# A change to a kernel

A Trainium2 kernel in raw Bass. Each change is traced through the code before it is run; then its result is given, and at the end why.

## The inputs

From the reference program:

~~~python
kernel_name = 'mk_adj_preln_d2_adj_512_702b9b'
_drawn_inputs = setup_inputs
def setup_inputs(seed: int = 0):
    np.random.seed(seed)
    _w = jnp.asarray
    def _rec_inputs():
        import jax
        import jax.numpy as jnp
        _gk = jax.random.key(seed)
        x = -0.0002928 + 1 * jax.random.normal(jax.random.fold_in(_gk, 1), (4096, 512), jnp.float32)
        _w = (1.0 + jnp.arange(4096, dtype=jnp.float32)) ** -0.5
        _w = _w / _w.mean()
        _pij = jnp.clip(0.00195312 * _w[:, None] * _w[None, :], 0.0, 1.0)
        _a = jax.random.uniform(jax.random.fold_in(_gk, 2), (4096, 4096)) < _pij
        _af = _a.astype(jnp.float32)
        adj = _af
        return x, adj
    x, adj = _rec_inputs()
    def _L0_gnn_setup():
        import jax, jax.numpy as jnp
        import numpy as np
        N = 8192
        D_IN = 512
        D_OUT = 512
        NEG_BIG = -9000000000000000.0
        key = jax.random.key(seed)
        kx, ka, kw, kb, kn, ke = jax.random.split(key, 6)
        x = jax.random.normal(kx, (N, D_IN), dtype=jnp.float32)
        adj = (jax.random.uniform(ka, (N, N)) > 0.9).astype(jnp.float32)
        stdv = 1.0 / np.sqrt(D_OUT)
        weight = jax.random.uniform(kw, (D_IN, D_OUT), minval=-stdv, maxval=stdv, dtype=jnp.float32)
        bias = jax.random.uniform(kb, (D_OUT,), minval=-stdv, maxval=stdv, dtype=jnp.float32)
        node_w = jax.random.uniform(kn, (D_IN, 1), minval=-1.0, maxval=1.0, dtype=jnp.float32)
        stdv_e = 1.0 / np.sqrt(D_IN)
        edge_w = jax.random.uniform(ke, (D_IN, D_IN), minval=-stdv_e, maxval=stdv_e, dtype=jnp.float32)
        return {'x': x, 'adj': adj, 'weight': weight, 'bias': bias, 'node_w': node_w, 'edge_w': edge_w}
    _L0_gnn_all = _L0_gnn_setup()
    _L0_gnn_in = {k: v for k, v in _L0_gnn_all.items() if k in ('weight', 'bias', 'node_w', 'edge_w', )}
    del _L0_gnn_all
    def _L1_gnn_setup():
        import jax, jax.numpy as jnp
        import numpy as np
        key = jax.random.key(seed)
        k1, k2, k3 = jax.random.split(key, 3)
        N, D_in, D_out = (8192, 512, 512)
        features = jax.random.normal(k1, (N, D_in), dtype=jnp.float32)
        adj = jax.random.uniform(k2, (N, N), dtype=jnp.float32)
        limit = float(np.sqrt(6.0 / (D_in + D_out)))
        weight = jax.random.uniform(k3, (D_in, D_out), dtype=jnp.float32, minval=-limit, maxval=limit)
        return {'features': features, 'adj': adj, 'weight': weight}
    _L1_gnn_all = _L1_gnn_setup()
    _L1_gnn_in = {k: v for k, v in _L1_gnn_all.items() if k in ('weight', )}
    del _L1_gnn_all
    return {
        "x": x,
        "adj": adj,
        "L0_gnn_weight": _L0_gnn_in["weight"],
        "L0_gnn_bias": _L0_gnn_in["bias"],
        "L0_gnn_node_w": _L0_gnn_in["node_w"],
        "L0_gnn_edge_w": _L0_gnn_in["edge_w"],
        "L1_gnn_weight": _L1_gnn_in["weight"],
    }
def setup_inputs(seed=0):
    import zlib
    import numpy as np
    out = dict(_drawn_inputs(seed))
    spreads = {}
    factors = {'L0_gnn_weight': 29.767, 'L0_gnn_node_w': 28.863, 'L0_gnn_edge_w': 35.327}
    for name, (base, spread) in spreads.items():
        noise = np.random.default_rng([zlib.crc32(name.encode()), seed]).standard_normal(out[name].shape)
        drawn = base * np.exp(spread * noise) if base else spread * noise
        out[name] = jnp.asarray(drawn.astype(out[name].dtype))
    for name, factor in factors.items():
        out[name] = (out[name] * factor).astype(out[name].dtype)
    return out
~~~

## The kernel

This version passes the check below. Parts that the changes do not touch are left out, as marked.

~~~python
from contextlib import ExitStack
import concourse.bass as bass
from concourse import mybir
import numpy as np
P = 128
N, D = 4096, 512
TILES = N // P
KD = D // P
CW = 512
CHUNKS = N // CW
BPC = CW // P
GT = 4
GROUPS = TILES // GT
EPS = 1e-5
NEG_BIG = -9000000000000000.0
H_SCALE = 64.0
W_SCALE = 64.0
G_SCALE = 8.0
S_SCALE = 16.0
P_SCALE = 256.0
Y_SCALE = 64.0
# ... lines 22 to 25 left out
class Row:
    def __init__(self, R, s, par):
        self.R, self.s, self.par = R, s, par
        self.tile = s * 2 + (SUPER * R + par)
        self.last = isinstance(s, int) and self.tile == TILES - 1
# ... lines 31 to 47 left out
def wait_from(engine, semaphore, value):
    if isinstance(value, int) and value <= 0:
        return
    engine.wait_ge(semaphore, value)
def build_program(nc, x, adj, weight, bias, node_w, edge_w, weight1, out):
    f32, f16 = mybir.dt.float32, mybir.dt.float16
    ALU, ACT, AX = mybir.AluOpType, mybir.ActivationFunctionType, mybir.AxisListType
    adj_16_dram = nc.dram_tensor("adj_16_scratch", (TILES, P, 2 * N), f16, kind="Internal").ap()[:, :, 0:N]
    y_dram = nc.dram_tensor("y_scratch", (TILES, P, 2, D), f16, kind="Internal").ap()
    scores_dram = nc.dram_tensor("scores_scratch", (TILES, P, N), f32, kind="Internal").ap()
    x1_dram = nc.dram_tensor("x1_scratch", (TILES, P, D), f32, kind="Internal").ap()
# ... lines 59 to 62 left out
    with ExitStack() as ctx:
        def sb(name, shape, dt):
            return ctx.enter_context(nc.sbuf_tensor(name, shape, dt))
        def sem(name):
            return ctx.enter_context(nc.semaphore(name))
        gT_hi = sb("gT_hi", [P, KD, N], f16)
        gT_lo = sb("gT_lo", [P, KD, N], f16)
        s_hi = sb("s_hi", [P, TILES, D], f16)
        s_lo = sb("s_lo", [P, TILES, D], f16)
        probs = sb("probs", [P, N], f32)
        adj_sb = sb("adj_sb", [P, 2, N], f32)
        w1_hl = sb("w1_hl", [P, 2, KD, D], f16)
        shared = sb("shared", [P, 8192], f16)
        g_cur = sb("g_cur", [P, 2, KD, P], f16)
        x_sb = sb("x_sb", [P, D], f32)
        scoresT_sb = sb("scoresT_sb", [P, 2, BPC, P], f32)
        loaded = sb("loaded", [P, 2, CW], f32)
        h1_sb = sb("h1_sb", [P, D], f32)
        h1T = sb("h1T", [P, 2, KD, P], f16)
# ... lines 82 to 92 stand in the diff
        node_neg = sb("node_neg", [P, 1], f32)
# ... lines 94 to 99 stand in the diff
        rough = sb("rough", [P, GT], f32)
        newton = sb("newton", [P, GT], f32)
        rstd = sb("rstd", [P, GT], f32)
        chunk_max = sb("chunk_max", [P, CHUNKS], f32)
        row_max = sb("row_max", [P, 1], f32)
        neg_max = sb("neg_max", [P, 1], f32)
        chunk_sum = sb("chunk_sum", [P, 2, CHUNKS], f32)
        row_sum = sb("row_sum", [P, 1], f32)
# ... lines 108 to 113 left out
        edge_hl = shared[:, 0:4096].rearrange("p (h k n) -> p h k n", h=2, k=KD)
        w_hl = shared[:, 4096:8192].rearrange("p (h k n) -> p h k n", h=2, k=KD)
        hT = probs[:, :].bitcast(f16).rearrange("p (s h k n) -> p s h k n", s=2, h=2, k=KD)
        xg = adj_sb[:, 0, :].rearrange("p (s t d) -> p s t d", s=2, t=GT)
        hg = adj_sb[:, 1, :].rearrange("p (s t d) -> p s t d", s=2, t=GT)
        stage_edge = s_lo[:, 24:32, :].rearrange("p a b -> p (a b)").bitcast(f32)
        stage_w = s_hi[:, 24:32, :].rearrange("p a b -> p (a b)").bitcast(f32)
# ... lines 121 to 126 left out
        y_hi = gT_hi[:, :, :].rearrange("p k n -> p (k n)").rearrange("p (j d) -> p j d", d=D)
        y_lo = gT_lo[:, :, :].rearrange("p k n -> p (k n)").rearrange("p (j d) -> p j d", d=D)
        adjT_grp = [adj_sb[:, :, :].rearrange("p s n -> p (s n)").bitcast(f16).rearrange("p (t n) -> p t n", t=GT),
                    s_hi[:, :, :].rearrange("p j d -> p (j d)").rearrange("p (t n) -> p t n", t=GT)]
        x1_grp = probs[:, :].rearrange("p (s t d) -> p s t d", s=2, t=GT)
        out_grp = s_lo[:, :, :].rearrange("p j d -> p (j d)").bitcast(f32).rearrange(
            "p (s t d) -> p s t d", s=4, t=GT)
        exact_adj = adj_sb[:, 0, :]
        exact_adjT = adj_sb[:, 1, :]
        exact_y = [s_hi[:, :, :].rearrange("p j d -> p (j d)").bitcast(f32).rearrange("p (j d) -> p j d", d=D),
                   s_lo[:, :, :].rearrange("p j d -> p (j d)").bitcast(f32).rearrange("p (j d) -> p j d", d=D)]
        exact_x1, exact_out = probs[:, 0:D], probs[:, D:2 * D]
        banks = ctx.enter_context(nc.psum_tensor("banks", [P, 8, 512], f32))
# ... lines 140 to 146 stand in the diff
        h1T_ps = y_ps = banks[:, 6, :]
        scoresT_ps = banks[:, 7, :]
        ident_made = sem("ident_made")
        ones_made = sem("ones_made")
        edge_in = sem("edge_in")
        weight_in = sem("weight_in")
        w1_in = sem("w1_in")
        node_in = sem("node_in")
        bias_in = sem("bias_in")
        w_hi_made = sem("w_hi_made")
        w_lo_made = sem("w_lo_made")
        xg_in = [sem("xg_in0"), sem("xg_in1")]
        stats_made = sem("stats_made")
        var_made = sem("var_made")
        rough_made = sem("rough_made")
        h_made = sem("h_made")
        hT_done = sem("hT_done")
        hT_hi_made = sem("hT_hi_made")
        hT_lo_made = sem("hT_lo_made")
        g_done = sem("g_done")
        g_hi_made = sem("g_hi_made")
        g_lo_made = sem("g_lo_made")
# ... lines 169 to 175 stand in the diff
        node_exp_made = sem("node_exp_made")
        node_total_done = sem("node_total_done")
        adj_in = [[sem("adj_in00"), sem("adj_in01")], [sem("adj_in10"), sem("adj_in11")]]
        x_in = sem("x_in")
        xb_made = sem("xb_made")
        g_cur_made = sem("g_cur_made")
        penalty_made = sem("penalty_made")
        score_done = sem("score_done")
# ... lines 184 to 233 left out
        def steps(engine, step, unroll_last=False, before=None):
# ... lines 235 to 251 left out
        def parts(i, row):
            if isinstance(i, int):
                return row is not None, 1 <= i <= TILES, i >= 2
            return True, True, True
        @block.sync
        def _(sp):
            sp.dma_start(xg[:, 0], x_groups[0]).then_inc(xg_in[0], 16)
            sp.dma_start(stage_edge.rearrange("p (k n) -> p k n", k=KD),
                         edge_w.rearrange("(k p) n -> p k n", p=P)).then_inc(edge_in, 16)
# ... lines 261 to 268 stand in the diff
            with sp.Fori(0, (GROUPS - 2) // 2) as s:
                for half_ in range(2):
                    g = s * 2 + half_
                    sp.wait_ge(h_made, g * GT + GT)
                    sp.dma_start(xg[:, half_], x_groups[bass.ds(g + 2, 1)].rearrange("o p t d -> (o p) t d")
                                 ).then_inc(xg_in[half_], 16)
            def load_adj(i, slot, hf):
                cols = slice(hf * N // 2, (hf + 1) * N // 2)
                sp.dma_start(adj_sb[:, slot, cols], adj_tiles[bass.ds(i, 1), :, cols].rearrange("o p n -> (o p) n")
                             ).then_inc(adj_in[slot][hf], 16)
            def load_x(i):
                sp.dma_start(x_sb[:, :], x_tiles[bass.ds(i, 1)].rearrange("o p d -> (o p) d")).then_inc(x_in, 16)
# ... lines 281 to 284 left out
            def load_scores(row, c):
                i = row.tile
                sp.wait_ge(masked, i * CHUNKS + (c - 1 if c >= 2 else 0))
                sp.dma_start(loaded[:, row.loaded_slot(c), :],
                             scores_dram[bass.ds(i, 1), :, c * CW:(c + 1) * CW].rearrange("o p n -> (o p) n")
                             ).then_inc(loaded_in[row.loaded_slot(c)], 16)
            def store_scoresT(row, c):
                slot = row.moved_slot(c)
                sp.wait_ge(scoresT_made, row.moved0 + c - row.R)
                sp.dma_start(scores_dram[c * BPC:(c + 1) * BPC, :, bass.ds(row.tile * P, P)].rearrange("b p n -> p b n"),
                             scoresT_sb[:, slot]).then_inc(scoresT_out[slot], 16)
            def store_y(y):
                sp.wait_ge(y_lo_made, y + 1)
                sp.dma_start(y_dram[bass.ds(y, 1)].rearrange("o p h d -> (o p) h d"), y_out[:, :, :]).then_inc(y_stored, 16)
            def store_adj_16(i, pair):
                sp.wait_ge(adj_16_made, i * CHUNKS + 2 * pair + 2)
                sp.dma_start(adj_16_dram[bass.ds(i, 1), :, pair * 2 * CW:(pair + 1) * 2 * CW].rearrange("o p n -> (o p) n"),
# ... lines 302 to 310 left out
            def load_y_early(j):
                for hl, to in ((0, y_hi), (1, y_lo)):
                    sp.dma_start(to[:, j, :], y_dram[j, :, hl, :]).then_inc(y_in_early, 16)
            def step(i, row=None):
                scores, products, layer1 = parts(i, row)
                R = row.R if row else 0
                if layer1:
                    sp.wait_ge(x1_made, i - 1)
# ... lines 319 to 324 stand in the diff
                    if scores and products and not row.last and c in (4, 7):
                        sp.wait_ge(probs_made, i * CHUNKS - (4 if c == 4 else 0))
                        load_adj(i + 1, 1 - row.par, 0 if c == 4 else 1)
                    if scores and c < R:
                        load_scores(row, c)
                    if scores and R == SUPERS - 1 and not row.last:
                        for n in (0, 1) if c == 2 else (c - 1,):
# ... lines 332 to 340 left out
                if scores and not row.last:
# ... lines 342 to 350 left out
            def load_adjT(G, t, slot, arrived):
                sp.dma_start_transpose(adjT_grp[slot][:, t].rearrange("p (j n) -> p j n", n=P),
                                       adj_16_dram[bass.ds(G * GT + t, 1)].rearrange("o p n -> (o p) n")).then_inc(arrived, 16)
            def load_x1(G, slot):
                sp.dma_start(x1_grp[:, slot], x1_dram[bass.ds(G * GT, GT)].rearrange("t p d -> p t d")).then_inc(x1_in[slot], 16)
# ... lines 356 to 378 left out
            def group(G, slot, ahead):
                for t in range(GT):
                    if ahead:
# ... lines 382 to 384 left out
                    sp.dma_start(out_tiles[bass.ds(G * GT + t, 1)].rearrange("o p d -> (o p) d"),
                                 out_grp[:, slot, t]).then_inc(out_stored[slot], 16)
                if ahead:
                    load_x1(G + 2, slot)
            with sp.Fori(0, GROUPS // 2 - 1) as s:
                group(s * 2, 0, True)
                group(s * 2 + 1, 1, True)
            group(GROUPS - 2, 0, False)
            group(GROUPS - 1, 1, False)
            for sl in range(2):
                sp.wait_ge(out_stored[sl], GROUPS // 2 * GT * 16)
            sp.wait_ge(odd_count_made, 1)
            with sp.If(sp.value_load(odd_count[0:1, 0:1]) > 0):
                with sp.Fori(0, TILES) as i:
                    sp.wait_ge(exact_adjT_done, i * CHUNKS)
                    sp.dma_start(exact_adj, adj_tiles[bass.ds(i, 1)].rearrange("o p n -> (o p) n")).then_inc(exact_adj_in, 16)
                    sp.wait_ge(exact_stored, i * 16)
                    sp.dma_start(exact_x1, x1_dram[bass.ds(i, 1)].rearrange("o p d -> (o p) d")).then_inc(exact_x1_in, 16)
                    sp.wait_ge(exact_out_made, i + 1)
                    sp.dma_start(out_tiles[bass.ds(i, 1)].rearrange("o p d -> (o p) d"), exact_out).then_inc(exact_stored, 16)
                sp.wait_ge(exact_stored, TILES * 16)
            with sp.Else():
                sp.wait_ge(odd_count_made, 1)
        @block.gpsimd
        def _(pool):
            nc.gpsimd.memset(ident[:, :], 0.0).then_inc(ident_made, 1)
# ... lines 411 to 418 stand in the diff
            with pool.Fori(0, GROUPS) as g:
                pool.wait_ge(var_made, g + 1)
                nc.gpsimd.tensor_tensor(rough[:, :], var_eps[:, :], half[:, :], ALU.pow).then_inc(rough_made, 1)
            pool.wait_ge(bias_in, 16)
            def copy_g(i):
                for hl, src in ((0, gT_hi), (1, gT_lo)):
                    nc.gpsimd.tensor_copy(g_cur[:, hl], src[:, :, bass.ds(i * P, P)]).then_inc(g_cur_made, 1)
            pool.wait_ge(g_lo_made, GROUPS * KD)
            pool.wait_ge(g_hi_made, GROUPS * KD)
            copy_g(0)
            def cast_adj(i, par, chunks):
                for c in chunks:
                    slot = c // 2 % 2
                    if c % 4 == 0:
                        pool.wait_ge(adj_in[par][c // 4], (i - par) * 8 + 16)
                    if c % 2 == 0:
                        wait_from(pool, adj_16_out[slot], (i * 2 + c // 4) * 16)
# ... lines 436 to 442 stand in the diff
                par = row.par if row else 0
                if scores:
                    cast_adj(i, par, range(1, 4))
                if layer1:
                    pool.wait_ge(var_made, i - 1 + GROUPS)
                    nc.gpsimd.tensor_tensor(rough[:, 0:1], var_eps[:, 0:1], half[:, 0:1], ALU.pow).then_inc(rough_made, 1)
                if scores:
# ... lines 450 to 453 left out
                if scores and not row.last:
                    cast_adj(i + 1, 1 - par, [0])
                    pool.wait_ge(score_done, row.computed0 + CHUNKS - row.R)
                    copy_g(i + 1)
            steps(pool, step, unroll_last=True)
            step(TILES)
            step(TILES + 1)
        @block.scalar
        def _(act):
            def hi_of_weight(to, src, arrived):
# ... lines 464 to 490 stand in the diff
            project(GROUPS - 1, 1, False)
            def exp_chunk(c, par):
                piece = probs[:, c * CW:(c + 1) * CW]
                nc.scalar.activation(piece, piece, ACT.Exp, bias=neg_max[:, :], scale=1.0 / E_SCALE,
                                     accum_out=chunk_sum[:, par, c:c + 1]).then_inc(exp_made, 1)
            def copy_scoresT(row, c):
                act.wait_ge(scoresT_done, row.moved0 + c - row.R)
# ... lines 498 to 501 left out
            def pT_hi_of(tile, c):
# ... lines 503 to 505 left out
                nc.scalar.activation(pT_hi[:, c % 2].rearrange("p b n -> p (b n)"), pT_ps[c % 2], ACT.Copy,
                                     scale=P_SCALE).then_inc(pT_hi_made, 1)
            def step(i, row=None):
                scores, products, layer1 = parts(i, row)
                par = row.par if row else 0
                first = isinstance(i, int) and i == 0
                for c in range(CHUNKS):
# ... lines 513 to 516 left out
                    if scores and c > row.R:
                        act.wait_ge(masked, i * CHUNKS + c + 1)
                        wait_from(act, scoresT_done, row.moved0 + c - row.R - 2)
                        nc.scalar.activation(raw[:, row.moved_slot(c), :], score_ps[row.score_bank(c)],
                                             ACT.Copy).then_inc(raw_made, 1)
                    if scores and c > row.R + 1:
                        copy_scoresT(row, c - 1)
                    if layer1 and c == 6:
# ... lines 525 to 532 stand in the diff
                    for c in range(AHEAD):
                        exp_chunk(c, par)
                    if row.R < CHUNKS - 1:
                        copy_scoresT(row, CHUNKS - 1)
                if layer1:
                    act.wait_ge(y_done, i - 1)
                    if scores:
                        wait_from(act, y_stored, (i - 2) * 16)
                    nc.scalar.activation(y_out[:, 0] if scores else y_hi[:, i - 2], y_ps, ACT.Copy,
                                         scale=Y_SCALE / (H_SCALE * W_SCALE)).then_inc(y_hi_made, 1)
# ... lines 543 to 547 left out
            def group(G, slot):
                for t in range(GT):
                    act.wait_ge(z_done, G * GT + t + 1)
                    nc.scalar.activation(out_grp[:, slot, t], banks[:, slot * GT + t, :], ACT.Relu,
                                         scale=1.0 / Y_SCALE).then_inc(relu_made, 1)
            group(0, 0)
            group(1, 1)
            with act.Fori(1, GROUPS // 2) as s:
# ... lines 556 to 559 left out
            with act.If(act.value_load(odd_count[0:1, 0:1]) > 0):
                with act.Fori(0, TILES) as i:
                    for c in range(CHUNKS):
# ... lines 563 to 565 left out
                        nc.scalar.activation(exact_adjT[:, c * CW:(c + 1) * CW], banks[:, c % 2, :],
# ... lines 567 to 569 left out
                    nc.scalar.activation(exact_out, banks[:, 2, :], ACT.Relu, scale=1.0 / Y_SCALE).then_inc(exact_relu_made, 1)
# ... lines 571 to 573 left out
        def _(dve):
            def lo_of(to, src, scale, hi, made):
                nc.vector.scalar_tensor_tensor(out=to, in0=src, scalar=scale, in1=hi,
                                               op0=ALU.mult, op1=ALU.subtract).then_inc(made, 1)
            def newton_step(n, width):
                nc.vector.tensor_tensor(newton[:, 0:width], rough[:, 0:width], rough[:, 0:width], ALU.mult).then_inc(stats_made, 1)
                dve.wait_ge(stats_made, n + 1)
                nc.vector.tensor_tensor(newton[:, 0:width], newton[:, 0:width], var_eps[:, 0:width], ALU.mult).then_inc(stats_made, 1)
                dve.wait_ge(stats_made, n + 2)
                nc.vector.tensor_scalar(newton[:, 0:width], newton[:, 0:width], -0.5 * H_SCALE, 1.5 * H_SCALE,
                                        ALU.mult, ALU.add).then_inc(stats_made, 1)
                dve.wait_ge(stats_made, n + 3)
                nc.vector.tensor_tensor(rstd[:, 0:width], newton[:, 0:width], rough[:, 0:width], ALU.mult).then_inc(stats_made, 1)
                dve.wait_ge(stats_made, n + 4)
            GROUP_STATS = GT + 1 + 4
# ... lines 589 to 622 stand in the diff
                    tile = bass.ds(g * GT + t, 1)
# ... lines 624 to 662 stand in the diff
            def make_penalty(i, c, par):
                if c % 4 == 0:
                    dve.wait_ge(adj_in[par][c // 4], (i - par) * 8 + 16)
                wait_from(dve, odd_made, i * CHUNKS + c - 1)
                nc.vector.tensor_scalar(penalty[:, c % 2], adj_sb[:, par, c * CW:(c + 1) * CW], 0.0,
                                        NEG_BIG * E_SCALE, ALU.is_le, ALU.mult).then_inc(penalty_made, 1)
            def times_adj(i, c, par):
                dve.wait_ge(exp_made, i * CHUNKS + c + 1)
                piece = probs[:, c * CW:(c + 1) * CW]
                nc.vector.tensor_tensor(piece, piece, adj_sb[:, par, c * CW:(c + 1) * CW], ALU.mult).then_inc(probs_made, 1)
# ... lines 673 to 679 left out
            def compare_adj(i, c, par):
                dve.wait_ge(adj_16_made, i * CHUNKS + c + 1)
                dve.wait_ge(masked, i * CHUNKS + c + 1)
                nc.vector.scalar_tensor_tensor(out=penalty[:, c % 2], in0=adj_sb[:, par, c * CW:(c + 1) * CW], scalar=1.0,
                                               in1=adj_16[:, c // 2 % 2, c % 2 * CW:(c % 2 + 1) * CW], op0=ALU.mult, op1=ALU.not_equal,
                                               accum_out=odd_chunk[:, c:c + 1]).then_inc(odd_made, 1)
            def pT_lo_of(tile, c):
                dve.wait_ge(pT_hi_made, tile * CHUNKS + c + 1)
                lo_of(pT_lo[:, c % 2].rearrange("p b n -> p (b n)"), pT_ps[c % 2], P_SCALE,
                      pT_hi[:, c % 2].rearrange("p b n -> p (b n)"), pT_lo_made)
            STATS0 = GROUPS * GROUP_STATS
            TILE_STATS = 2 + 4
            def step(i, row=None):
                scores, products, layer1 = parts(i, row)
                par = row.par if row else 0
                first = isinstance(i, int) and i == 0
                last = isinstance(i, int) and i == TILES
                if scores:
                    make_penalty(i, 0, par)
                if last:
                    dve.wait_ge(odd_tile_made, TILES)
                    nc.vector.tensor_reduce(out=odd_row[:, :], in_=odd_tile[:, :], axis=AX.X, op=ALU.add).then_inc(odd_row_made, 1)
                for c in range(CHUNKS):
                    if layer1 and c == 2:
                        dve.wait_ge(stats_made, STATS0 + (i - 2) * TILE_STATS + 1)
# ... lines 705 to 708 left out
                    if layer1 and c == 1:
                        dve.wait_ge(x1_made, i - 1)
                        nc.vector.bn_stats(stats[:, 0, :], x_sb[:, :]).then_inc(stats_made, 1)
                    if layer1 and c == 2:
                        nc.vector.bn_aggr(moments[:, 0, :], stats[:, 0, :]).then_inc(stats_made, 1)
# ... lines 714 to 718 left out
                    if scores:
                        source = loaded[:, row.loaded_slot(c), :] if c < row.R else score_ps[row.score_bank(c)]
# ... lines 721 to 725 left out
                    if layer1 and c == 2:
                        base = STATS0 + (i - 2) * TILE_STATS
                        dve.wait_ge(stats_made, base + 2)
                        nc.vector.tensor_scalar(var_eps[:, 0:1], moments[:, 0, 1:2], EPS, None, ALU.add).then_inc(var_made, 1)
                    if layer1 and c == 3:
                        base = STATS0 + (i - 2) * TILE_STATS
                        dve.wait_ge(rough_made, i - 1 + GROUPS)
                        newton_step(base + 2, 1)
                        wait_from(dve, h1T_done, i - 2)
                        nc.vector.tensor_scalar(h1_sb[:, :], x_sb[:, :], moments[:, 0, 0:1], rstd[:, 0:1],
                                                ALU.subtract, ALU.mult).then_inc(h1_made, 1)
                    if layer1 and c == 6:
                        dve.wait_ge(h1T_hi_made, i - 1)
                        nc.vector.scalar_tensor_tensor(out=h1T[:, 1].rearrange("p k n -> p (k n)"), in0=h1T_ps, scalar=0.0,
                                                       in1=h1T[:, 0].rearrange("p k n -> p (k n)"),
                                                       op0=ALU.max, op1=ALU.subtract).then_inc(h1T_lo_made, 1)
                    if first and c == 2:
# ... lines 743 to 755 stand in the diff
                    dve.wait_ge(masked, i * CHUNKS + CHUNKS)
                    nc.vector.tensor_reduce(out=row_max[:, :], in_=chunk_max[:, :], axis=AX.X, op=ALU.max).then_inc(max_step, 1)
                    dve.wait_ge(max_step, i * 2 + 1)
                    nc.vector.tensor_scalar(neg_max[:, :], row_max[:, :], -1.0 / E_SCALE, None, ALU.mult).then_inc(max_step, 1)
                    for c in range(AHEAD):
                        times_adj(i, c, par)
                    compare_adj(i, CHUNKS - 1, par)
                if layer1:
                    dve.wait_ge(y_hi_made, i - 1)
                    lo_of(y_out[:, 1] if scores else y_lo[:, i - 2], y_ps, Y_SCALE / (H_SCALE * W_SCALE),
                          y_out[:, 0] if scores else y_hi[:, i - 2], y_lo_made)
# ... lines 767 to 773 stand in the diff
                    dve.wait_ge(sum_step, base + 2)
                    nc.vector.tensor_tensor(row_fac[:, :], row_rec[:, :], node_att[:, bass.ds(i - 1, 1)], ALU.mult).then_inc(sum_step, 1)
                if scores:
                    pT_lo_of(i, 0)
                    dve.wait_ge(odd_made, i * CHUNKS + CHUNKS)
                    nc.vector.tensor_reduce(out=odd_tile[:, bass.ds(i, 1)], in_=odd_chunk[:, :], axis=AX.X,
                                            op=ALU.add).then_inc(odd_tile_made, 1)
                if products:
                    dve.wait_ge(sum_step, base + 3)
                    dve.wait_ge(xb_made, i)
                    dve.wait_ge(att_done, i * CHUNKS)
                    nc.vector.scalar_tensor_tensor(out=x_sb[:, :], in0=att_ps[1 - par], scalar=row_fac[:, :], in1=x_sb[:, :],
                                                   op0=ALU.mult, op1=ALU.add).then_inc(x1_made, 1)
# ... lines 787 to 789 left out
            with dve.Fori(0, GROUPS // 2) as s:
# ... lines 791 to 797 left out
            with dve.If(dve.value_load(odd_count[0:1, 0:1]) > 0):
                dve.wait_ge(z_done, TILES)
                for sl in range(2):
                    dve.wait_ge(out_stored[sl], GROUPS // 2 * GT * 16)
                for h in range(2):
                    rows = slice(h * TILES // 2, (h + 1) * TILES // 2)
                    nc.vector.tensor_tensor(exact_y[h], y_hi[:, rows, :], y_lo[:, rows, :], ALU.add).then_inc(exact_y_made, 1)
# ... lines 805 to 807 left out
                    nc.vector.tensor_tensor(exact_out, exact_out, exact_x1, ALU.add).then_inc(exact_out_made, 1)
            with dve.Else():
                dve.wait_ge(odd_count_made, 1)
        @block.tensor
        def _(pe):
            def product(bank, stationary, moving, done):
                for k in range(KD):
                    for n, (a, b) in enumerate(((0, 0), (0, 1), (1, 0))):
# ... lines 816 to 851 stand in the diff
            project(0, 0, True)
            with pe.Fori(0, (GROUPS - 2) // 2) as s:
                project(s * 2 + 1, 1, True)
                project(s * 2 + 2, 0, True)
            project(GROUPS - 1, 1, False)
            def transpose_scores(row, c):
                m = row.moved0 + c - row.R - 1
                pe.wait_ge(raw_made, m + 1)
                wait_from(pe, scoresT_made, m)
                transposed(scoresT_ps, lambda b: raw[:, row.moved_slot(c), b * P:(b + 1) * P], scoresT_done)
            def transpose_h1(tile):
                pe.wait_ge(h1_made, tile + 1)
                wait_from(pe, y_lo_made, tile)
                transposed(h1T_ps, lambda k: h1_sb[:, k * P:(k + 1) * P], h1T_done)
# ... lines 866 to 873 left out
            def add_products(i, c, par):
# ... lines 875 to 878 left out
                for b in range(BPC):
                    j = c * BPC + b
                    for m, (pT, s) in enumerate(((pT_hi, s_hi), (pT_hi, s_lo), (pT_lo, s_hi))):
                        last = nc.tensor.matmul(att_ps[1 - par], pT[:, c % 2, b, :], s[:, j, :], start=(j == 0 and m == 0),
                                                stop=(j == TILES - 1 and m == 2))
                last.then_inc(att_done, 1)
            def step(i, row=None):
                scores, products, layer1 = parts(i, row)
                par = row.par if row else 0
                first = isinstance(i, int) and i == 0
                last = isinstance(i, int) and i == TILES
                for c in range(CHUNKS):
# ... lines 891 to 902 left out
                    if layer1 and c == 5:
                        if last:
# ... lines 905 to 908 left out
                    if first and c == 0:
                        pe.wait_ge(node_step, 2)
                        nc.tensor.matmul(y_ps[:, 0:P], node_row[:, :], ident[:, :], start=True, stop=True).then_inc(node_row_done, 1)
                    if last and c == 2:
# ... lines 913 to 915 left out
                    if first and c == 5:
# ... lines 917 to 929 left out
            def add_rows(slot, t, blocks):
                for j in blocks:
                    for m, y in enumerate((y_hi, y_lo)):
                        last = nc.tensor.matmul(banks[:, slot * GT + t, :], adjT_grp[slot][:, t, j * P:(j + 1) * P],
                                                y[:, j, :], start=(j == 0 and m == 0), stop=(j == TILES - 1 and m == 1))
                if blocks[-1] == TILES - 1:
                    last.then_inc(z_done, 1)
# ... lines 937 to 954 left out
            with pe.Fori(1, GROUPS // 2) as s:
# ... lines 956 to 961 left out
            with pe.If(pe.value_load(odd_count[0:1, 0:1]) > 0):
                pe.wait_ge(relu_made, TILES)
                pe.wait_ge(exact_y_made, 2)
                with pe.Fori(0, TILES) as i:
                    for c in range(CHUNKS):
# ... lines 967 to 970 left out
                        transposed(banks[:, c % 2, :], lambda b: exact_adj[:, c * CW + b * P:c * CW + (b + 1) * P],
# ... lines 972 to 974 left out
                    for j in range(TILES):
                        last = nc.tensor.matmul(banks[:, 2, :], exact_adjT[:, j * P:(j + 1) * P],
                                                exact_y[j // (TILES // 2)][:, j % (TILES // 2), :],
                                                start=(j == 0), stop=(j == TILES - 1))
                    last.then_inc(exact_z_done, 1)
# ... lines 980 to 982 left out
def kernel(**inputs):
# ... lines 984 to 991 left out
    out = nc.dram_tensor("out", (N, D), mybir.dt.float32, kind="ExternalOutput").ap()
# ... lines 993 to 995 left out
~~~

## The check

Each version is built for the chip and then run in the instruction-level simulator with its race detector on. The run must end, and the outputs must be finite and agree with the reference within bounds. A version can fail by a data race, a semaphore race, a deadlock, NaN or inf, wrong values, a read of memory that it has not written, or a refusal by the build. The simulator fills memory that was never written with NaN and refuses most reads of bytes that still belong to an earlier tile.

## Change 1, to the kernel above

~~~diff
--- before.py
+++ after.py
@@ -82,11 +82,8 @@
         y_out = sb("y_out", [P, 2, D], f16)
         bias_sb = sb("bias_sb", [P, D], f32)
         ident = sb("ident", [P, P], f32)
-        ident_16 = sb("ident_16", [P, P], f16)
         ones = sb("ones", [P, P], f32)
         half = sb("half", [P, GT], f32)
-        node_f = sb("node_f", [P, KD], f32)
-        node_hl = sb("node_hl", [P, 2, KD], f16)
         logits = sb("logits", [P, TILES], f32)
         node_att = sb("node_att", [P, TILES], f32)
         node_col = sb("node_col", [P, 1], f32)
@@ -94,6 +91,8 @@
         node_sum = sb("node_sum", [P, 1], f32)
         node_rec = sb("node_rec", [P, 1], f32)
         node_row = loaded[:, 0, 0:P]
+        node_products = loaded[:, 1, :]
+        node_w_sb = h1_sb
         stats = sb("stats", [P, GT, 6], f32)
         moments = sb("moments", [P, GT, 2], f32)
         var_eps = sb("var_eps", [P, GT], f32)
@@ -140,7 +139,6 @@
         hT_ps = [banks[:, b, :] for b in (0, 1)]
         g_ps = [banks[:, b, :] for b in (2, 3)]
         s_ps = [banks[:, b, :] for b in (4, 5)]
-        node_ps = banks[:, 6, :]
         score_ps = [banks[:, b, :] for b in (0, 1)]
         pT_ps = [banks[:, b, :] for b in (2, 3)]
         att_ps = [banks[:, b, :] for b in (4, 5)]
@@ -169,7 +167,6 @@
         s_done = sem("s_done")
         s_hi_made = sem("s_hi_made")
         s_lo_made = sem("s_lo_made")
-        node_done = sem("node_done")
         logits_made = sem("logits_made")
         node_step = sem("node_step")
         node_row_done = sem("node_row_done")
@@ -261,8 +258,7 @@
             sp.dma_start(xg[:, 1], x_groups[1]).then_inc(xg_in[1], 16)
             sp.dma_start(stage_w.rearrange("p (k n) -> p k n", k=KD),
                          weight.rearrange("(k p) n -> p k n", p=P)).then_inc(weight_in, 16)
-            with nc.allow_non_contiguous_dma(reason="512 words, once"):
-                sp.dma_start(node_f[:, :], node_w.rearrange("(k p) o -> p (k o)", p=P)).then_inc(node_in, 16)
+            sp.dma_start(node_w_sb[:, :], node_w.rearrange("n o -> o n").to_broadcast((P, D))).then_inc(node_in, 16)
             sp.dma_start(stage_w1.rearrange("p (k n) -> p k n", k=KD),
                          weight1.rearrange("(k p) n -> p k n", p=P)).then_inc(w1_in, 16)
             sp.dma_start(bias_sb[:, :], bias.rearrange("(o n) -> o n", o=1).to_broadcast((P, D))).then_inc(bias_in, 16)
@@ -319,6 +315,7 @@
                     sp.dma_start(x1_dram[bass.ds(i - 2, 1)].rearrange("o p d -> (o p) d"), x_sb[:, :]).then_inc(x1_out, 16)
                 if scores and not products:
                     sp.wait_ge(hT_done, GROUPS * KD)
+                    sp.wait_ge(logits_made, TILES)
                     load_adj(1, 1, 0)
                     load_adj(1, 1, 1)
                 for c in range(2, CHUNKS):
@@ -411,8 +408,6 @@
             pool.wait_ge(ident_made, 1)
             nc.gpsimd.affine_select(out=ident[:, :], in_=ident[:, :], compare_op=ALU.not_equal, fill=1.0,
                                     base=0, pattern=[[-1, P]], channel_multiplier=1).then_inc(ident_made, 1)
-            pool.wait_ge(ident_made, 2)
-            nc.gpsimd.tensor_copy(ident_16[:, :], ident[:, :]).then_inc(ident_made, 1)
             nc.gpsimd.memset(half[:, :], -0.5).then_inc(ones_made, 1)
             nc.gpsimd.memset(ones[:, :], 1.0).then_inc(ones_made, 1)
             pool.wait_ge(ones_made, 2)
@@ -436,7 +431,7 @@
                     wait_from(pool, odd_made, i * CHUNKS + c - 3)
                     nc.gpsimd.tensor_tensor(adj_16[:, slot, c % 2 * CW:(c % 2 + 1) * CW], adj_sb[:, par, c * CW:(c + 1) * CW],
                                             ones[:, 0:1].to_broadcast((P, CW)), ALU.mult).then_inc(adj_16_made, 1)
-            pool.wait_ge(node_done, GROUPS)
+            pool.wait_ge(s_done, TILES)
             cast_adj(0, 0, [0])
             def step(i, row=None):
                 scores, products, layer1 = parts(i, row)
@@ -464,27 +459,29 @@
                 act.wait_ge(arrived, 16)
                 nc.scalar.activation(to, src, ACT.Copy, scale=W_SCALE).then_inc(w_hi_made, 1)
             hi_of_weight(edge_hl[:, 0].rearrange("p k n -> p (k n)"), stage_edge, edge_in)
-            hi_of_weight(w_hl[:, 0].rearrange("p k n -> p (k n)"), stage_w, weight_in)
-            hi_of_weight(node_hl[:, 0], node_f[:, :], node_in)
             def hT_hi(g, k, slot):
                 act.wait_ge(hT_done, g * KD + k + 1)
-                wait_from(act, node_done, g - 1)
+                wait_from(act, s_done, (g - 1) * GT)
                 nc.scalar.activation(hT[:, slot, 0, k], hT_ps[k % 2], ACT.Relu).then_inc(hT_hi_made, 1)
             def project(g, slot, ahead):
+                first = isinstance(g, int) and g == 0
                 for m in range(KD):
-                    if ahead:
+                    if ahead and not first:
                         hT_hi(g + 1, m, 1 - slot)
                     act.wait_ge(g_done, g * KD + m + 1)
                     nc.scalar.activation(gT_hi[:, m, bass.ds(g * CW, CW)], g_ps[m % 2], ACT.Copy,
                                          scale=G_SCALE / (H_SCALE * W_SCALE)).then_inc(g_hi_made, 1)
                 for t in range(GT):
+                    if first:
+                        hT_hi(1, t, 1)
                     act.wait_ge(s_done, g * GT + t + 1)
                     nc.scalar.activation(s_hi[:, bass.ds(g * GT + t, 1)].rearrange("p o d -> p (o d)"), s_ps[t % 2],
                                          ACT.Copy, scale=S_SCALE / (H_SCALE * W_SCALE)).then_inc(s_hi_made, 1)
             for k in range(KD):
                 hT_hi(0, k, 0)
+            hi_of_weight(w_hl[:, 0].rearrange("p k n -> p (k n)"), stage_w, weight_in)
+            project(0, 0, True)
             hi_of_weight(w1_hl[:, 0].rearrange("p k n -> p (k n)"), stage_w1, w1_in)
-            project(0, 0, True)
             with act.Fori(0, (GROUPS - 2) // 2) as s:
                 project(s * 2 + 1, 1, True)
                 project(s * 2 + 2, 0, True)
@@ -525,8 +522,8 @@
                         act.wait_ge(h1T_done, i - 1)
                         nc.scalar.activation(h1T[:, 0].rearrange("p k n -> p (k n)"), h1T_ps, ACT.Relu).then_inc(h1T_hi_made, 1)
                     if first and c == 4:
-                        act.wait_ge(node_step, 3)
-                        nc.scalar.activation(node_att[:, :], logits[:, :], ACT.Exp, bias=node_neg[:, :],
+                        act.wait_ge(node_step, 4)
+                        nc.scalar.activation(node_att[:, :], logits[:, :], ACT.Exp, bias=node_neg[:, :], scale=1.0 / H_SCALE,
                                              accum_out=node_sum[:, :]).then_inc(node_exp_made, 1)
                 if scores:
                     act.wait_ge(max_step, i * 2 + 2)
@@ -589,34 +586,53 @@
             def gather_stats(g, slot):
                 for t in range(GT):
                     nc.vector.bn_stats(stats[:, t, :], xg[:, slot, t]).then_inc(stats_made, 1)
-            def normalise(g, slot):
-                base = g * GROUP_STATS
+            def gather_variances(g):
                 for t in range(GT):
                     last = nc.vector.bn_aggr(moments[:, t, :], stats[:, t, :])
                 last.then_inc(stats_made, 1)
-                dve.wait_ge(stats_made, base + GT + 1)
+                dve.wait_ge(stats_made, g * GROUP_STATS + GT + 1)
                 nc.vector.tensor_scalar(var_eps[:, :], moments[:, :, 1], EPS, None, ALU.add).then_inc(var_made, 1)
+            def normalise(g, slot):
                 dve.wait_ge(rough_made, g + 1)
-                newton_step(base + GT + 1, GT)
+                newton_step(g * GROUP_STATS + GT + 1, GT)
                 for t in range(GT):
                     nc.vector.tensor_scalar(hg[:, slot, t], xg[:, slot, t], moments[:, t, 0:1], rstd[:, t:t + 1],
                                             ALU.subtract, ALU.mult).then_inc(h_made, 1)
+            def add_logits(g, slot, t):
+                wait_from(dve, logits_made, g * GT + t)
+                nc.vector.scalar_tensor_tensor(out=node_products, in0=hg[:, slot, t], scalar=0.0, in1=node_w_sb[:, :],
+                                               op0=ALU.max, op1=ALU.mult,
+                                               accum_out=logits[:, bass.ds(g * GT + t, 1)]).then_inc(logits_made, 1)
             def hT_lo(g, k, slot):
                 dve.wait_ge(hT_hi_made, g * KD + k + 1)
                 nc.vector.scalar_tensor_tensor(out=hT[:, slot, 1, k], in0=hT_ps[k % 2], scalar=0.0, in1=hT[:, slot, 0, k],
                                                op0=ALU.max, op1=ALU.subtract).then_inc(hT_lo_made, 1)
             def project(g, slot, ahead, x_count):
+                first = isinstance(g, int) and g == 0
                 for m in range(KD):
-                    if ahead:
+                    if ahead and not first:
                         hT_lo(g + 1, m, 1 - slot)
                     dve.wait_ge(g_hi_made, g * KD + m + 1)
                     cols = bass.ds(g * CW, CW)
                     lo_of(gT_lo[:, m, cols], g_ps[m % 2], G_SCALE / (H_SCALE * W_SCALE), gT_hi[:, m, cols], g_lo_made)
+                    if first and m == 0:
+                        dve.wait_ge(stats_made, GROUP_STATS + GT)
+                        gather_variances(1)
+                    if first and m == 1:
+                        normalise(1, 1)
+                    if first and m == 2:
+                        dve.wait_ge(node_in, 16)
+                        for t in range(GT):
+                            add_logits(0, 0, t)
+                    if not first:
+                        add_logits(g, slot, m)
                 if x_count is not None:
                     dve.wait_ge(xg_in[slot], x_count)
                     dve.wait_ge(hT_done, g * KD + KD)
                     gather_stats(g + 2, slot)
                 for t in range(GT):
+                    if first:
+                        hT_lo(1, t, 1)
                     if t == 0 and x_count is not None:
                         dve.wait_ge(stats_made, (g + 2) * GROUP_STATS + GT)
                     dve.wait_ge(s_hi_made, g * GT + t + 1)
@@ -624,39 +640,36 @@
                     lo_of(s_lo[:, tile].rearrange("p o d -> p (o d)"), s_ps[t % 2], S_SCALE / (H_SCALE * W_SCALE),
                           s_hi[:, tile].rearrange("p o d -> p (o d)"), s_lo_made)
                     if t == 0 and x_count is not None:
+                        gather_variances(g + 2)
+                    if t == 1 and x_count is not None:
                         normalise(g + 2, slot)
-                dve.wait_ge(node_done, g + 1)
-                nc.vector.tensor_scalar(logits[:, bass.ds(g * GT, GT)], node_ps[:, 0:GT], 1.0 / (H_SCALE * W_SCALE), None,
-                                        ALU.mult).then_inc(logits_made, 1)
             dve.wait_ge(ones_made, 2)
             dve.wait_ge(xg_in[0], 16)
             gather_stats(0, 0)
-            dve.wait_ge(stats_made, 0 * GROUP_STATS + GT)
+            dve.wait_ge(stats_made, GT)
+            gather_variances(0)
             normalise(0, 0)
             dve.wait_ge(w_hi_made, 1)
             lo_of(edge_hl[:, 1].rearrange("p k n -> p (k n)"), stage_edge, W_SCALE,
                   edge_hl[:, 0].rearrange("p k n -> p (k n)"), w_lo_made)
             for k in range(KD):
                 hT_lo(0, k, 0)
-            dve.wait_ge(w_hi_made, 3)
+            dve.wait_ge(xg_in[1], 16)
+            gather_stats(1, 1)
+            dve.wait_ge(w_hi_made, 2)
             lo_of(w_hl[:, 1].rearrange("p k n -> p (k n)"), stage_w, W_SCALE,
                   w_hl[:, 0].rearrange("p k n -> p (k n)"), w_lo_made)
-            lo_of(node_hl[:, 1], node_f[:, :], W_SCALE, node_hl[:, 0], w_lo_made)
-            dve.wait_ge(xg_in[1], 16)
-            gather_stats(1, 1)
-            dve.wait_ge(stats_made, 1 * GROUP_STATS + GT)
-            normalise(1, 1)
-            dve.wait_ge(w_hi_made, 4)
+            project(0, 0, True, 32)
+            dve.wait_ge(w_hi_made, 3)
             lo_of(w1_hl[:, 1].rearrange("p k n -> p (k n)"), stage_w1, W_SCALE,
                   w1_hl[:, 0].rearrange("p k n -> p (k n)"), w_lo_made)
-            project(0, 0, True, 32)
             with dve.Fori(0, (GROUPS - 4) // 2) as s:
                 project(s * 2 + 1, 1, True, s * 16 + 32)
                 project(s * 2 + 2, 0, True, s * 16 + 48)
             project(GROUPS - 3, 1, True, GROUPS // 2 * 16)
             project(GROUPS - 2, 0, True, None)
             project(GROUPS - 1, 1, False, None)
-            dve.wait_ge(logits_made, GROUPS)
+            dve.wait_ge(logits_made, TILES)
             nc.vector.tensor_reduce(out=node_col[:, :], in_=logits[:, :], axis=AX.X, op=ALU.max).then_inc(node_step, 1)
             dve.wait_ge(node_step, 1)
             nc.vector.tensor_scalar(node_row[:, :], ones[:, :], node_col[:, :], None, ALU.mult).then_inc(node_step, 1)
@@ -743,13 +756,15 @@
                         dve.wait_ge(node_row_done, 1)
                         nc.vector.tensor_reduce(out=node_neg[:, :], in_=y_ps[:, 0:P], axis=AX.X, op=ALU.max,
                                                 negate=True).then_inc(node_step, 1)
+                        dve.wait_ge(node_step, 3)
+                        nc.vector.tensor_scalar(node_neg[:, :], node_neg[:, :], 1.0 / H_SCALE, None, ALU.mult).then_inc(node_step, 1)
                     if last and c == 3:
                         dve.wait_ge(odd_total_done, 1)
                         nc.vector.tensor_scalar(odd_count[:, :], y_ps[:, 0:1], 1.0, None, ALU.mult).then_inc(odd_count_made, 1)
                     if first and c == 6:
                         dve.wait_ge(node_total_done, 1)
                         nc.vector.reciprocal(node_rec[:, :], y_ps[:, 0:1]).then_inc(node_step, 1)
-                        dve.wait_ge(node_step, 4)
+                        dve.wait_ge(node_step, 5)
                         nc.vector.tensor_scalar(node_att[:, :], node_att[:, :], node_rec[:, :], 1.0 / (P_SCALE * S_SCALE),
                                                 ALU.mult, ALU.mult).then_inc(node_step, 1)
                 if scores:
@@ -767,7 +782,7 @@
                 if products:
                     base = (i - 1) * 3
                     if isinstance(i, int) and i == 1:
-                        dve.wait_ge(node_step, 5)
+                        dve.wait_ge(node_step, 6)
                     nc.vector.reduce_sum(out=row_sum[:, :], in_=chunk_sum[:, 1 - par, :], axis=AX.X).then_inc(sum_step, 1)
                     dve.wait_ge(sum_step, base + 1)
                     nc.vector.reciprocal(row_rec[:, :], row_sum[:, :]).then_inc(sum_step, 1)
@@ -816,36 +831,33 @@
                         last = nc.tensor.matmul(bank, stationary(a, k), moving(b, k), start=(k == 0 and n == 0),
                                                 stop=(k == KD - 1 and n == 2))
                 last.then_inc(done, 1)
-            def transposed(bank, block_of, done, identity=ident):
+            def transposed(bank, block_of, done):
                 for b in range(BPC):
-                    last = nc.tensor.transpose(bank[:, b * P:(b + 1) * P], block_of(b), identity[:, :])
+                    last = nc.tensor.transpose(bank[:, b * P:(b + 1) * P], block_of(b), ident[:, :])
                 last.then_inc(done, 1)
             def transpose_h(g, k, slot):
                 pe.wait_ge(h_made, g * GT + GT)
                 wait_from(pe, hT_lo_made, g * KD + k - 1)
                 transposed(hT_ps[k % 2], lambda t: hg[:, slot, t, k * P:(k + 1) * P], hT_done)
             def project(g, slot, ahead):
+                first = isinstance(g, int) and g == 0
                 for m in range(KD):
-                    if ahead:
+                    if ahead and not first:
                         transpose_h(g + 1, m, 1 - slot)
                     if m == 0:
                         pe.wait_ge(hT_lo_made, g * KD + KD)
                     wait_from(pe, g_lo_made, g * KD + m - 1)
                     product(g_ps[m % 2], lambda a, k: edge_hl[:, a, k, m * P:(m + 1) * P],
                             lambda b, k: hT[:, slot, b, k, :], g_done)
-                if isinstance(g, int) and g == 0:
-                    pe.wait_ge(w_lo_made, 3)
-                wait_from(pe, logits_made, g)
+                if first:
+                    pe.wait_ge(w_lo_made, 2)
                 for t in range(GT):
+                    if first:
+                        transpose_h(1, t, 1)
                     wait_from(pe, s_lo_made, g * GT + t - 1)
                     rows = slice(t * P, (t + 1) * P)
                     product(s_ps[t % 2], lambda a, k: hT[:, slot, a, k, rows], lambda b, k: w_hl[:, b, k, :], s_done)
-                    for k in range(KD):
-                        for n, (a, b) in enumerate(((0, 0), (0, 1), (1, 0))):
-                            last = nc.tensor.matmul(node_ps[:, t:t + 1], hT[:, slot, a, k, rows], node_hl[:, b, k:k + 1],
-                                                    start=(k == 0 and n == 0), stop=(k == KD - 1 and n == 2))
-                last.then_inc(node_done, 1)
-            pe.wait_ge(ident_made, 3)
+            pe.wait_ge(ident_made, 2)
             for k in range(KD):
                 transpose_h(0, k, 0)
             pe.wait_ge(w_lo_made, 1)
~~~

### Trace

1. The hunks in order.
 - SBUF: `ident_16`, `node_f`, `node_hl` go. `node_products` aliases `loaded[:, 1, :]` and `node_w_sb` aliases `h1_sb`.
 - `node_ps` (bank 6) and `node_done` go.
 - sp: `node_w` is broadcast to [128, 512], `node_in`. Step 0 also waits `logits_made` 32.
 - pool: the third `ident_made` increment goes, and the wait before `cast_adj(0, 0, [0])` becomes `s_done` 32.
 - act: weight order changes, `hT_hi` waits `s_done`, group 0 moves the group 1 conversions into its t loop, and Exp gets a scale and `node_step` 4.
 - dve: `normalise` is split, `add_logits` is added, group 0 is reordered, `w_hi_made` counts shift, `node_neg` is rescaled, and `node_step` becomes 5 and 6.
 - pe: the node matmuls go, group 0 interleaves `transpose_h(1, t, 1)`, and waits become `w_lo_made` 2 and `ident_made` 2.

2. Is the new DMA legal? `node_w` is (512, 1). "n o -> o n" gives (1, 512) with last step 1, and the partition step becomes 0. The destination names each element once, and the source may repeat. It is the same form as the bias load, 512 fp32 into 512 fp32. Contiguous in the last dim, so dropping `allow_non_contiguous_dma` costs nothing.

3. Who touches `h1_sb` besides? DVE writes it at `h1_made`, in a layer1 step (i >= 2). Before that DVE has executed `dve.wait_ge(logits_made, TILES)`, so all 32 reads of the weight are over. The first read follows `dve.wait_ge(node_in, 16)` at group 0, m == 2. Closed.

4. `loaded[:, 1, :]` against `load_scores`: those DMAs run only for c < R, after `masked` of at least i*CHUNKS for a row with earlier supers. `masked` rises only in DVE's steps, after the `logits_made` 32 wait. `node_row` is in slot 0, columns 0 to 127, disjoint. Write after write among the 32 instructions: `wait_from(dve, logits_made, g * GT + t)` awaits each predecessor: 0 skipped, then 1, 2, 3; for g = 7, t = 3 it is 31. Closed.

5. `add_logits` reads `hg`, which DVE itself wrote. The Trainium skill, in its Vector engine page, says that a same-engine read after write is not made safe by the DRAIN. Is `h_made` observed? For group 0, DVE has waited `g_hi_made` 1; ACT waited `g_done` 1; PE waited `h_made` 4 in `transpose_h(0, ...)`. So the chain covers all four tiles. For group 1, m = 0, `hT_lo(2, 0, 0)` waits `hT_hi_made` 9, hence `hT_done` 9, hence `h_made` 12. For g = 7 there is no ahead call, but `g_hi_made` 29 follows PE's transposes of group 7, which waited `h_made` 32. Closed by the chain.

6. Overwriting `hg[slot]` by `normalise(g + 2, slot)`: PE's readers are covered by `dve.wait_ge(hT_done, g * KD + KD)`. DVE's own `add_logits(g, slot, 3)` stands earlier in a strict FIFO, and the newton steps wait on DVE increments issued later. For the last groups, slot 1 of `adj_sb` is overwritten by `load_adj(1, 1, ...)`. It now waits `hT_done` 32 and `logits_made` 32. That is the new wait that guards the DVE reads of `hg`. Closed.

7. Stats counts, GROUP_STATS = 9. Group 0: 4, then 5, newton to 9. `gather_stats(1, 1)`: 13. In `project(0)` the wait is 9 + 4 = 13, variances give 14 and the wait is 1*9+5 = 14. `normalise(1, 1)` uses n = 14, to 18. `gather_stats(2, 0)`: 22, wait 22, variances 23, wait 23, newton n = 23, to 27. Group 7 is prepared in `project(5)` with base 63, ending at 72 = STATS0. `var_eps` of g + 2 is written after `rough_made` g + 2 was awaited, so the pool read of the former value is over. `rough` is rewritten only after the new `var_made`, issued after the last newton read completed. Closed.

8. Reordered group 0, as a cycle hunt. PE: four transposes, four g products, `w_lo_made` 2, then per t `transpose_h(1, t, 1)` and an s product. The transpose needs `h_made` 8 and `hT_lo_made` 3, 4, 5, 6. DVE reaches `normalise(1, 1)` after `g_hi_made` 2, which needs only the first two g products. `w_lo_made` 2 precedes project on DVE and needs `w_hi_made` 2, made by ACT before its project. At t = 0 DVE wants `hT_hi_made` 5; ACT makes it from `hT_done` 5; then s product 0 needs no `s_lo_made`. `gather_stats(2, 0)` waits `xg_in[0]` 32, loaded after `h_made` 4. No cycle at t = 0. At t = 3: PE needs `hT_lo_made` 6 and `s_lo_made` 2, both from DVE's t = 1. `normalise(2, 0)` at t = 1 needs only the pool's third pow.

9. A middle trip, g = 1: PE's `transpose_h(2, 0, 0)` needs `h_made` 12 and `hT_lo_made` 7, both from DVE's `project(0)`. ACT's `hT_hi(2, 0, 0)` waits `s_done` 4, all readers of `hT` slot 0 for group 0, g products being earlier in PE order. At g = 7: `s_done` 24, groups 0 to 5. The replacement is exact. Banks 0 and 1 are rewritten only after `hT_lo_made`, banks 4 and 5 after `s_lo_made` t - 1.

10. Removed `node_done` waits: DVE formerly awaited all PE reads of `shared` with it. Does `penalty`, if carved from `shared`, now race? DVE's last project waits `s_hi_made` 32, ACT waited `s_done` 32, PE is finished with `edge_hl`, `w_hl` and `hT`. Pool waits `s_done` 32 directly. Closed.

11. Weight counts: `w_hi_made` edge 1, w 2, w1 3; `w_lo_made` likewise. DVE waits 1, 2, 3. The late w1 conversion reads `stage_w1`, whose definition is in left-out lines, so whether group 0 overwrites it cannot be shown. The same holds for any later wait on `w_lo_made` or use of `ident_16`; no verdict rests on them.

12. Operands of `scalar_tensor_tensor`: `hg` tile and `node_w_sb` both [128, 512] at partition 0, so no quadrant difference; `max` with 0.0 then `mult`; accum into one fp32 column. `compare_adj` already uses accum_out on this instruction, though with a static column and op1 `not_equal`. The Trainium skill does not say which operation folds the accumulator; `odd_chunk` being used as a count fits an addition.

13. Values: hg is 64*h, so logits are 64 times true. `node_neg` = -max(64*l), waited at 3, then multiplied by 1/64 giving count 4. Exp computes l - max. The reciprocal makes 5, the scaled `node_att` makes 6, and products wait 6. PE's wait of 2 is unaffected. The fp32 product replaces a split fp16 one, so accuracy does not suffer.

14. `ident_made` 2 covers memset and `affine_select`, the only writers of `ident`.

15. Every printed count and alias closes. The riskiest new access is the DVE read of `hg` for group 7 against the adjacency load into the same bytes, closed by `sp.wait_ge(logits_made, TILES)`. What remains is the accumulator fold and the unseen `stage_w1`. The forecast is a pass.

Verdict before the run: it passes the check (chance of passing: 84 in 100).

### Result

The version passed the check.

## Why change 1 passed

A near version failed with a data race:

~~~text
RaceCondition: Single-core race (core 0)
WRITE(adj_sb) without proper synchronization with prior op READ(adj_sb) which is DVE instruction #245, but this WRITE is only synchronized with DVE instructions through #243. The current op is SDMA packets on HWDGE queue of SP (qSPDynamicHW) engines 0,1,2,3,4,5,6,7,8,9,10,11,12,13,14,15 (#16 on engine 0).
[cut]
~~~

From that version to this one:

~~~diff
--- before.py
+++ after.py
@@ -316,4 +316,5 @@
                 if scores and not products:
                     sp.wait_ge(hT_done, GROUPS * KD)
+                    sp.wait_ge(logits_made, TILES)
                     load_adj(1, 1, 0)
                     load_adj(1, 1, 1)
~~~

`adj_sb[:, 1, :]` is also `hg`: the first half of its columns is slot 0, the second is slot 1. Before the change only PE's transposes read `hg`, so `hT_done` 32 was enough before `load_adj(1, 1, 0)` and `load_adj(1, 1, 1)`. The change adds DVE readers, `add_logits`.

`hT_done` 32 does not cover them. PE's last transpose, `transpose_h(7, 3, 1)`, waits only for `hT_lo_made` 7*4+3-1 = 30, which is `hT_lo(7, 1, 1)`. DVE issues one `lo_of` and then `add_logits(6, 0, 1)` after it. The next two logits of group 6 and all four of group 7 are later still. `sp.wait_ge(logits_made, TILES)` closes this, because each of the 32 `add_logits` increments `logits_made` once, on completion.

The near version differs only in that wait. Its message reports a write of `adj_sb` by SP's queue, synchronised with DVE through #243, against a read by #245. The distance of two fits `hT_lo(7, 1, 1)` and `add_logits(6, 0, 1)`, so the pair is likely that one and the load `load_adj(1, 1, 0)`; the message does not name them.

The deciding rule comes from the code and the message: a load into reused bytes must be ordered after the last read of every compute engine that reads them.

On a chip. No chip run of this version is shown, and a pass in the simulator leaves that open.

The trace in hindsight. The forecast was right. Step 6 decided it: it set the new wait against the DVE reads of `hg`. Steps 6 and 15 did not work out how far `hT_done` 32 reaches on DVE; step 15 named only group 7, while three reads of group 6 were open as well. The result settles, for the simulator, step 12's doubt about the accumulator of `scalar_tensor_tensor`, since the outputs agree with the reference, and step 11's about `stage_w1`, later waits on `w_lo_made` and uses of `ident_16`, which rested on left-out lines. Step 10's `penalty` in `shared` was also a supposition about left-out lines; no race was reported.

To carry over. When work moves to another engine and reads a buffer whose bytes are later reloaded under another name, recount which instruction of the new reader the reload's existing wait implies, and require a wait that covers the last read.
